# A change to a kernel

A Trainium2 kernel in raw Bass. Each change is traced through the code before it is run; then its result is given, and at the end why.

## The inputs

From the reference program:

~~~python
kernel_name = 'mk_xattn_ffn_d1_seqx_r4_4917d7'
~~~

The reference program's inputs, by name, type and shape:

~~~text
x: float32 [16, 256, 256]
ctx_768: float32 [16, 256, 192]
L0_xattn_w_q: float32 [256, 1024]
L0_xattn_w_k: float32 [192, 1024]
L0_xattn_w_v: float32 [192, 1024]
L0_xattn_w_o: float32 [1024, 256]
L0_xattn_b_o: float32 [256]
L0_ffn_router_w: float32 [256, 8]
L0_ffn_router_b: float32 [8]
L0_ffn_w1: float32 [8, 256, 1024]
L0_ffn_b1: float32 [8, 1024]
L0_ffn_w2: float32 [8, 1024, 256]
L0_ffn_b2: float32 [8, 256]
~~~

## The kernel

This version passes the check below. Parts that the changes do not touch are left out, as marked.

~~~python
from contextlib import ExitStack
import concourse.bass as bass
from concourse import mybir
F32 = mybir.dt.float32
F32R = mybir.dt.float32r
BF16 = mybir.dt.bfloat16
I32 = mybir.dt.int32
ALU = mybir.AluOpType
ACT = mybir.ActivationFunctionType
AX = mybir.AxisListType
P = 128
B, S, D = 16, 256, 256
CD = 192
HD = 64
INNER = 1024
PAIRS = INNER // P
ST = S // P
DC = D // P
NE, HID = 8, 1024
HC = HID // P
N = B * S
CAP = -(-N * 5 // (NE * 4))
ET = CAP // P
EPS = 1e-5
SCALE = HD ** -0.5
BIG = 65536.0
ID, GATE = D, D + 1
ROW = D + 1 + NE
HALF = CAP // 2
PERIODS = B * PAIRS // 2
PER_B = PAIRS // 2
UNITS = 4
XRING = 4
TURNS = -(-ET // 2)
TURN_AFTER = (3, 5, 7)
WSPLITS = 4
SPLITS = [(0, 0, 256), (1, 0, 256), (0, 256, 512), (1, 256, 512), (0, 512, 1024), (1, 512, 1024)]
VSPLITS = [(2, 0, 512), (2, 512, 1024), (3, 0, 512), (3, 512, 1024)]
assert CAP == ET * P and CAP % 2 == 0 and HALF <= 512
def timeline():
    def steps(names, n):
        return [(name, n) for name in names.split()]
    xt, q, k = "xt xt_hi xt_lo", "q q_hi q_lo", "k k_hi k_lo"
    half = ("inv0 norm0 norm1", "inv1 norm2 norm3")
# ... lines 45 to 125 left out
def w_piece(w, cut):
    n = w.shape[1] // (WSPLITS // 2)
    return w[:, cut * n:(cut + 1) * n, :]
TIMELINE = timeline()
WORK_BANKS = 3
TURN_BANK = (4, 0, 1, 4)
APART = {("x2t", B - 2): 2, ("logits", B - 2): 3, ("pos", B - 2): 4, ("logits", B - 1): 4}
GATHER = ((2, 3), (0, 1))
UP_BANK = (6, 2)
WORKS = [(s.removesuffix("_most"), n) for s, n in TIMELINE
         if s in ("xt", "q", "k", "v", "pv", "o_most", "x2t", "logits", "pos")
         or s == "o" and n < ST * (B - 1)]
WORKS = [w for w in WORKS if w not in APART]
WORK_READ = {"xt": "xt_lo", "q": "q_lo", "k": "k_lo", "v": "v_sb", "pv": "a_lo", "o": "x2", "x2t": "x2t_sb",
             "logits": "biased", "pos": "slots"}
def build(nc, x, ctxt, wq, wk, wv, wo, bo, rw, rb, w1, b1, w2, b2, out):
    es = ExitStack()
    with es:
        sems = {}
        def sem(name):
            if name not in sems:
                sems[name] = es.enter_context(nc.semaphore("s_" + name))
            return sems[name]
        def sb(stack, name, shape, dt=F32):
            return stack.enter_context(nc.sbuf_tensor(name, [P, *shape], dt))
        psum = es.enter_context(nc.psum_tensor("psum", [P, 8, 512], F32))
        table = nc.dram_tensor("slot_table", [NE * CAP, ROW], F32, kind="Internal").ap()
        ident = sb(es, "ident", [P])
# ... lines 154 to 207 left out
        before = sb(rest, "before", [NE], BF16)
# ... lines 209 to 212 left out
        late = es.enter_context(ExitStack())
        w1r, w2r = sb(late, "w1r", [DC, HID]), sb(late, "w2r", [HC, D])
        w1h, w1l, w2h, w2l = [], [], [], []
        for r in range(2):
            w1h.append(sb(late, f"w1h{r}", [DC, HID], F32R))
            w1l.append(sb(late, f"w1l{r}", [DC, HID], F32R))
            w2h.append(sb(late, f"w2h{r}", [HC, D], F32R))
            w2l.append(sb(late, f"w2l{r}", [HC, D], F32R))
        hidh, hidl = (sb(late, n, [HC, CAP], F32R) for n in ("hidh", "hidl"))
        hid = sb(late, "hid", [2, CAP])
        bufh, bufl = (sb(late, n, [2, DC, CAP], F32R) for n in ("bufh", "bufl"))
        rows = sb(late, "rows", [2, ET, ROW])
        rowi = sb(late, "rowi", [2, ET], I32)
        y = sb(late, "y", [2, ET, D])
        b2_all = sb(late, "b2_all", [NE, D])
        flat = lambda t: t.rearrange("p a b s -> p (a b s)") if len(t.shape) == 4 else t
        spread_hi = [xth[:, h, :, :] for h in range(2)]
        spread_lo = [xtl[:, h, :, :] for h in range(2)]
        onehot = [[flat(a[:, :, :, :])[:, 0:CAP] for a in pair] for pair in ((qh, ql), (kh, kl))]
        numbers_i, numbers = v[:, 0, 0, 0:CAP].bitcast(I32), v[:, 0, 1, 0:CAP]
        base_rows = prob[:, 0, :, :, :].rearrange("p u t s -> p (u t s)")[:, 0:ET * D]\
# ... lines 234 to 236 left out
        vraw = [flat(prob[:, 1, 0:2, :, :]), flat(v[:, 1, 1, :])]
        def piece(which, lo, hi, place):
            if which == 3:
                half, part = lo // 512, slice(lo // P, hi // P)
                return wo_raw[:, half, :, :], woh[:, part, :], wol[:, part, :]
            return (place.rearrange("p (k n) -> p k n", k=2), (wqh, wkh, wvh)[which][:, :, lo:hi],
                    (wql, wkl, wvl)[which][:, :, lo:hi])
        def pieces(at):
            return piece(*SPLITS[at], raw[at])
        def vpieces(at):
            return piece(*VSPLITS[at], vraw[at % 2])
        out_rows = out
        block = es.enter_context(nc.Block())
        def all_scattered(eng):
            for r in range(3):
                eng.wait_ge(sem(f"scatter{r}"), 16 * 2 * ST * ((B + 2 - r) // 3))
        def all_stored(eng):
            eng.wait_ge(sem("spare_clear"), 16)
            for r in range(2):
                eng.wait_ge(sem(f"x2_out{r}"), 16 * B // 2)
        def rows_ready(eng, e):
            if e == 0:
                eng.wait_ge(sem("rows_first"), 16)
            else:
                eng.wait_ge(sem(f"rows_in{e % 2}"), 16 * ((e + 1) // 2))
        @block.sync
        def _(sp):
            def load_x(b):
                if b >= XRING:
                    sp.wait_ge(sem("x2"), ST * (b - XRING + 1))
                sp.dma_start(xin[:, b % XRING, :, :], x[b].rearrange("(t p) d -> p t d", p=P))\
                  .then_inc(sem(f"x_in{b % XRING}"), 16)
            def load_ctx(b):
                if b >= 2:
                    sp.wait_ge(sem("ctx"), b - 1)
                cols = slice(b * S, (b + 1) * S)
                sp.dma_start(c0[:, b % 2, :], ctxt[0:P, cols]).then_inc(sem(f"ctx_in{b % 2}"), 16)
                for h in range(2):
                    sp.dma_start(c1[h * HD:(h + 1) * HD, b % 2, :], ctxt[P:CD, cols])\
                      .then_inc(sem(f"ctx_in{b % 2}"), 16)
            def load_piece(which, lo, hi, dst, done):
                w = (wq, wk, wv, wo)[which]
                if which == 0:
                    sp.dma_start(dst, w[:, lo:hi].rearrange("(k p) n -> p k n", p=P)).then_inc(sem(done), 16)
                elif which == 3:
                    sp.dma_start(dst, w[lo:hi, :].rearrange("(k p) n -> p k n", p=P)).then_inc(sem(done), 16)
                else:
                    sp.dma_start(dst[:, 0, :], w[0:P, lo:hi]).then_inc(sem(done), 16)
                    for h in range(2):
                        sp.dma_start(dst[h * HD:(h + 1) * HD, 1, :], w[P:CD, lo:hi]).then_inc(sem(done), 16)
            def load_split(at):
                load_piece(*SPLITS[at], pieces(at)[0], f"w_in{at}")
            def load_vsplit(at):
                load_piece(*VSPLITS[at], vpieces(at)[0], f"v_in{at}")
# ... lines 291 to 314 left out
            sp.dma_start(out_rows[N:N + CAP, :].rearrange("(s p) w -> p s w", p=P),
                         blank[:, :, 0:D]).then_inc(sem("spare_clear"), 16)
            def load_w(e):
                if e >= 1:
                    sp.wait_ge(sem("wsplit_hi"), WSPLITS * e)
                    sp.wait_ge(sem("wsplit_lo"), WSPLITS * e)
                sp.dma_start(w1r[:, :, :], w1[e].rearrange("(k p) n -> p k n", p=P)).then_inc(sem("w1_in"), 16)
                sp.dma_start(w2r[:, :, :], w2[e].rearrange("(k p) n -> p k n", p=P)).then_inc(sem("w2_in"), 16)
            def load_rows(e):
                if e == 0:
                    sp.dma_start(rows[:, 0, :, D:ROW], table[0:CAP, D:ROW].rearrange("(s p) w -> p s w", p=P))\
                      .then_inc(sem("rows_first"), 16)
                    return
                if e >= 2:
                    sp.wait_ge(sem("y"), ET * (e - 1))
                sp.dma_start(rows[:, e % 2, :, :],
                             table[e * CAP:(e + 1) * CAP, :].rearrange("(s p) w -> p s w", p=P))\
                  .then_inc(sem(f"rows_in{e % 2}"), 16)
            def load_base():
                for r in range(3):
                    sp.wait_ge(sem(f"scatter{r}"), 16 * 2 * ST * ((B - r) // 3))
                sp.wait_ge(sem("turn"), UNITS * (PERIODS - 1))
                sp.dma_start(base_rows, table[0:CAP, 0:D].rearrange("(s p) w -> p s w", p=P))\
                  .then_inc(sem("base_in"), 16)
            for b in range(B):
                if b + 3 < B:
                    load_ctx(b + 3)
# ... lines 342 to 358 left out
            for e in range(2, NE):
                load_w(e)
                if e + 1 < NE:
                    load_rows(e + 1)
            sp.wait_ge(sem("added"), 16 * ET * NE)
        @block.gpsimd
        def _(pool):
            done = [0]
            def link(ins):
                done[0] += 1
                ins.then_inc(sem("pool"), 1)
                pool.wait_ge(sem("pool"), done[0])
            def link_as(name, ins):
                ins.then_inc(sem(name), 1)
                told[name] = told.get(name, 0) + 1
                pool.wait_ge(sem(name), told[name])
# ... lines 375 to 405 left out
            def vsplit(w):
                pool.wait_ge(sem(f"v_in{w}"), 48 if VSPLITS[w][0] == 2 else 16)
                whole, head, rest_ = vpieces(w)
                link(pool.tensor_copy(head, whole))
                pool.tensor_tensor(rest_, whole, head.bitcast(F32), ALU.subtract).then_inc(sem("vsplit"), 1)
            def split_w(piece):
                part, cut = divmod(piece, WSPLITS // 2)
                pool.wait_ge(sem("wsplit_hi"), piece + 1)
                pool.tensor_tensor(w_piece((w1l, w2l)[part][0], cut), w_piece((w1r, w2r)[part], cut),
                                   w_piece((w1h, w2h)[part][0], cut).bitcast(F32), ALU.subtract)\
                    .then_inc(sem("wsplit_lo"), 1)
            def residual(b):
                pool.wait_ge(sem("const_in"), 48)
                pool.wait_ge(sem("ln1"), b + 1)
                for t in range(ST):
                    link_as("residual", pool.tensor_tensor(xin[:, b % XRING, t, :], xin[:, b % XRING, t, :],
                                                           bo_all[:, :], ALU.add))
# ... lines 423 to 438 left out
            def iota():
                pool.wait_ge(sem("pv"), PERIODS - PER_B)
                link(pool.iota(numbers_i, pattern=[[1, CAP]], base=1, channel_multiplier=0))
                link_as("iota", pool.tensor_copy(numbers, numbers_i))
            def row_lo(b):
                at = b - (B - 2)
                pool.wait_ge(sem("row_hi"), at + 1)
                link_as("row_lo", pool.tensor_tensor(spread_lo[at], row[:, b % 3, :, 0:D], spread_hi[at].bitcast(F32),
                                                     ALU.subtract))
# ... lines 448 to 488 left out
                pool.wait_ge(sem("rowi"), e + 1)
# ... lines 490 to 498 left out
        def _(pe):
            work = {w: n for n, w in enumerate(WORKS)}
            def bank(stage, n):
                if (stage, n) in APART:
                    pe.wait_ge(sem("exp"), UNITS * PERIODS)
                    pe.wait_ge(sem("probt"), UNITS * PERIODS - 1)
                    return psum[:, APART[stage, n], :]
                at = work[stage, n]
                if at >= WORK_BANKS:
                    s, m = WORKS[at - WORK_BANKS]
                    pe.wait_ge(sem(WORK_READ[s]), m + 1)
                return psum[:, 5 + at % WORK_BANKS, :]
            def products(dst, terms):
                for j, (lhs, rhs) in enumerate(terms):
                    mm = pe.matmul(dst, lhs, rhs, start=(j == 0), stop=(j == len(terms) - 1))
                return mm
            def warm(at):
                for j in range(at):
                    pe.transpose(psum[:, 4, j % 4 * P:(j % 4 + 1) * P], ident[:, :], ident[:, :])
            def xt(b):
                dst = bank("xt", b)
                pe.wait_ge(sem("ln1"), b + 1)
                for k in range(DC):
                    for t in range(ST):
                        mm = pe.transpose(dst[:, k * S + t * P:k * S + (t + 1) * P],
                                          xn[:, t, k * P:(k + 1) * P], ident[:, :])
                mm.then_inc(sem("xt"), 1)
            def q(n):
                b, dst = n // 4, bank("q", n)
                pe.wait_ge(sem("xt_lo"), b + 1)
                if n <= 2:
                    pe.wait_ge(sem("split_lo"), 2 * n + 1)
                for cc in range(2):
                    cols = slice((n % 4 * 2 + cc) * P, (n % 4 * 2 + cc + 1) * P)
                    mm = products(dst[:, cc * S:(cc + 1) * S],
                                  [(w[:, k, cols], a[:, b % 2, k, :]) for k in range(DC)
                                   for w, a in ((wqh, xth), (wqh, xtl), (wql, xth))])
                mm.then_inc(sem("q"), 1)
# ... lines 537 to 548 left out
            def v_(n):
                b, half, t = n // 4, n % 4 // 2, n % 2
                dst = bank("v", n)
                pe.wait_ge(sem("ctx"), b + 1)
                if n in (0, 2):
                    pe.wait_ge(sem("vsplit"), 1 if n == 0 else 2)
                cols, tt = slice(half * 512, half * 512 + 512), slice(t * P, (t + 1) * P)
                products(dst, [(c0h[:, b % 2, tt], wvh[:, 0, cols]), (c0l[:, b % 2, tt], wvh[:, 0, cols]),
                               (c0h[:, b % 2, tt], wvl[:, 0, cols]), (c1s[:, b % 2, tt], wvh[:, 1, cols]),
                               (c1s[:, b % 2, tt], wvl[:, 1, cols])]).then_inc(sem("v"), 1)
# ... lines 559 to 617 left out
            def o_most(n):
                o(n, range(PAIRS - 2))
            def o_(n):
                o(n, range(PAIRS - 2, PAIRS) if n >= ST * (B - 1) else range(PAIRS))
            def x2t_(b):
                dst = bank("x2t", b)
                pe.wait_ge(sem("ln2"), b + 1)
                for k in range(DC):
                    for t in range(ST):
                        mm = pe.transpose(dst[:, k * S + t * P:k * S + (t + 1) * P],
                                          row[:, b % 3, t, k * P:(k + 1) * P], ident[:, :])
                mm.then_inc(sem("x2t"), 1)
            def logits_of(dst, t):
                for k in range(DC):
                    for h in range(2):
                        r = slice(h * HD, (h + 1) * HD)
                        mm = pe.matmul(dst[r, t * NE:(t + 1) * NE], x2t[:, k, t * P + h * HD:t * P + (h + 1) * HD],
                                       rwt[:, k, :], start=(k == 0), stop=(k == DC - 1))
                return mm
            def logits(b):
                dst = bank("logits", b)
                pe.wait_ge(sem("x2t_sb"), b + 1)
                for t in range(ST):
                    mm = logits_of(dst, t)
                mm.then_inc(sem("logits"), 1)
            def x2t_part(n):
                b, t = divmod(n, ST)
                pe.wait_ge(sem("centered"), t + 1)
                pe.wait_ge(sem("probt"), UNITS * PERIODS - 1)
                for k in range(DC):
                    mm = pe.transpose(psum[:, t, k * P:(k + 1) * P], row[:, b % 3, t, k * P:(k + 1) * P], ident[:, :])
                mm.then_inc(sem("x2t_part"), 1)
            def logits_part(n):
                b, t = divmod(n, ST)
                dst = bank("logits", b) if t == 0 else psum[:, APART["logits", b], :]
                pe.wait_ge(sem("x2t_part_sb"), t + 1)
                pe.wait_ge(sem("slots"), b)
                mm = logits_of(dst, t)
                if t == ST - 1:
                    mm.then_inc(sem("logits"), 1)
# ... lines 658 to 683 left out
            def pos(b):
                dst = bank("pos", b)
                pe.wait_ge(sem("chosen"), b + 1)
                products(dst[:, 0:NE], [(upto[:, :], chosen[:, 0, :]), (ones[:, :], before[:, :])])
                products(dst[:, NE:2 * NE], [(upto[:, :], chosen[:, 1, :]), (ones[:, :], chosen[:, 0, :]),
                                             (ones[:, :], before[:, :])]).then_inc(sem("pos"), 1)
            pe.wait_ge(sem("ident"), 1)
            steps = dict(warm=warm, xt=xt, q=q, k=k, v=v_, scores=scores, pv=pv, o=o_, o_most=o_most, x2t=x2t_, logits=logits, pos=pos,
                         x2t_part=x2t_part, logits_part=logits_part, base=base, spread=spread,
                         turn0=lambda m: turn(m, 0), turn1=lambda m: turn(m, 1), turn2=lambda m: turn(m, 2),
                         turn3=lambda m: turn(m, 3))
            for stage, n in TIMELINE:
                if stage in steps:
                    steps[stage](n)
            def turn_rows(e, u):
                rows_ready(pe, e)
                at = TURNS * (e - 1) + u
                pe.wait_ge(sem("buf_lo"), max(2, at + 1))
                for s in range(2 * u, min(2 * u + 2, ET)):
                    for kk in range(DC):
                        col = (s - 2 * u) * D + kk * P
                        mm = pe.transpose(psum[:, at % 2, col:col + P],
                                          rows[:, e % 2, s, kk * P:(kk + 1) * P], ident[:, :])
                mm.then_inc(sem("turn_rows"), 1)
            def up(e):
                r = e % 2
                pe.wait_ge(sem("buf_lo"), 2 + TURNS * e if e else 1)
                pe.wait_ge(sem("wsplit_lo"), WSPLITS * e + WSPLITS // 2)
                for j in range(HC):
                    at = HC * e + j
                    if at >= 2:
                        pe.wait_ge(sem("gelu"), at - 1)
                    cols = slice(j * P, (j + 1) * P)
                    for half in range(2):
                        hs = slice(half * HALF, (half + 1) * HALF)
                        if at == 0 and half == 1:
                            pe.wait_ge(sem("buf_lo"), 2)
                        mm = products(psum[:, UP_BANK[at % 2] + half, 0:HALF],
                                      [(w[:, kk, cols], a[:, r, kk, hs]) for kk in range(DC)
                                       for w, a in ((w1h[r], bufh), (w1h[r], bufl), (w1l[r], bufh))])
                    mm.then_inc(sem("up"), 1)
                    if 1 <= e < NE - 1 and j in TURN_AFTER:
                        turn_rows(e + 1, TURN_AFTER.index(j))
            def down(e):
                r = e % 2
                pe.wait_ge(sem("wsplit_lo"), WSPLITS * (e + 1))
                for s in range(ET):
                    at = ET * e + s
                    if at >= 2:
                        pe.wait_ge(sem("y"), at - 1)
                    ss = slice(s * P, (s + 1) * P)
                    dst = psum[:, 4 + at % 2, 0:D]
                    for j in range(HC):
                        if s == 0:
                            pe.wait_ge(sem("hid_lo"), HC * e + j + 1)
                        for m, (a, w) in enumerate(((hidh, w2h[r]), (hidh, w2l[r]), (hidl, w2h[r]))):
                            mm = pe.matmul(dst, a[:, j, ss], w[:, j, :], start=(j == 0 and m == 0),
                                           stop=(j == HC - 1 and m == 2))
                    mm.then_inc(sem("down"), 1)
                    if e == 0 and s < TURNS:
                        turn_rows(1, s)
            for e in range(NE):
                up(e)
                down(e)
        @block.scalar
        def _(act):
            copy = lambda dst, src, **kw: act.activation(dst, src, ACT.Copy, **kw)
            def work_bank(stage, n):
                if (stage, n) in APART:
                    return psum[:, APART[stage, n], :]
                return psum[:, 5 + WORKS.index((stage, n)) % WORK_BANKS, :]
            def split(w):
                act.wait_ge(sem(f"w_in{w}"), 48 if SPLITS[w][0] in (1, 2) else 16)
                whole, head, _ = pieces(w)
                copy(head, whole).then_inc(sem("split_hi"), 1)
            def xt(b):
                act.wait_ge(sem("xt"), b + 1)
                if b >= 2:
                    act.wait_ge(sem("q"), 4 * (b - 1))
                copy(xth[:, b % 2, :, :], work_bank("xt", b).rearrange("p (k s) -> p k s", k=DC))\
                    .then_inc(sem("xt_hi"), 1)
            def q(n):
                act.wait_ge(sem("q"), n + 1)
                if n >= 2:
                    act.wait_ge(sem("scores"), 4 * (n - 1))
                copy(qh[:, n % 2, :, :], work_bank("q", n).rearrange("p (c s) -> p c s", c=2), scale=SCALE)\
                    .then_inc(sem("q_hi"), 1)
            def k(n):
                act.wait_ge(sem("k"), n + 1)
                if n >= 2:
                    act.wait_ge(sem("scores"), 4 * (n - 1))
                copy(kh[:, n % 2, :, :], work_bank("k", n).rearrange("p (c s) -> p c s", c=2))\
                    .then_inc(sem("k_hi"), 1)
            def v_(n):
                b, half, t = n // 4, n % 4 // 2, n % 2
                act.wait_ge(sem("v"), n + 1)
                if n <= 4:
                    act.wait_ge(sem("split_lo"), (1, 2, 3, 4, 6)[n])
                if n == 5:
                    act.wait_ge(sem("vsplit"), 2)
                if b >= 2:
                    act.wait_ge(sem("pv"), PER_B * (b - 1))
                copy(v[:, b % 2, t, half * 512:half * 512 + 512], work_bank("v", n)).then_inc(sem("v_sb"), 1)
            def exps(m, u):
                act.wait_ge(sem("max"), UNITS * m + u + 1)
                if m == 1 and u == 0:
                    act.wait_ge(sem("vsplit"), 1)
                if m >= 2:
                    act.wait_ge(sem("turn"), UNITS * (m - 2) + u + 1)
                for qb in range(ST):
                    last = act.activation(prob[:, m % 2, u, qb, :], psum[:, u, qb * S:(qb + 1) * S], ACT.Exp,
                                          bias=negmax[:, m % 2, u, qb:qb + 1],
                                          accum_out=total[:, m % 2, u, qb:qb + 1])
                last.then_inc(sem("exp"), 1)
            def turn(m, u):
                act.wait_ge(sem("turn"), UNITS * m + u + 1)
                if m == 1 and u == 0:
                    act.wait_ge(sem("split_lo"), 5)
                if m >= 2:
                    act.wait_ge(sem("pv"), m - 1)
                copy(probt[:, m % 2, u, :, :], psum[:, TURN_BANK[u], :].rearrange("p (k s) -> p k s", k=ST))\
                    .then_inc(sem("probt"), 1)
            def pv(m):
                b, c = divmod(2 * m, PAIRS)
                act.wait_ge(sem("pv"), m + 1)
                if m == PER_B:
                    act.wait_ge(sem("vsplit"), 4)
                if b >= 2:
                    act.wait_ge(sem("o"), ST * (b - 1))
                copy(ah[:, b % 2, c:c + 2, :], work_bank("pv", m).rearrange("p (c s) -> p c s", c=2))\
                    .then_inc(sem("a_hi"), 1)
            def x2t_(b):
                act.wait_ge(sem("x2t"), b + 1)
                if b >= 1:
                    act.wait_ge(sem("logits"), b)
                copy(x2t[:, :, :], work_bank("x2t", b).rearrange("p (k s) -> p k s", k=DC))\
                    .then_inc(sem("x2t_sb"), 1)
            def x2t_part(n):
                b, t = divmod(n, ST)
                act.wait_ge(sem("x2t_part"), t + 1)
                act.wait_ge(sem("logits"), b)
                copy(x2t[:, :, t * P:(t + 1) * P], psum[:, t, 0:DC * P].rearrange("p (k s) -> p k s", k=DC))                    .then_inc(sem("x2t_part_sb"), 1)
            def scale(b):
                act.wait_ge(sem("ln2_rstd"), b + 1)
                act.wait_ge(sem("x2t_part"), ST)
                for t in range(ST):
                    last = act.activation(row[:, b % 3, t, 0:D], row[:, b % 3, t, 0:D], ACT.Copy,
                                          scale=rstd["ln2"][:, t:t + 1])
                last.then_inc(sem("ln2"), 1)
            def row_hi(b):
                act.wait_ge(sem("ln2"), b + 1)
                act.wait_ge(sem("q"), PERIODS)
                copy(spread_hi[b - (B - 2)], row[:, b % 3, :, 0:D]).then_inc(sem("row_hi"), 1)
            def gate(b):
                act.wait_ge(sem("shifted"), b + 1)
                act.activation(lexp[:, :, :], lshift[:, :, :], ACT.Exp).then_inc(sem("gate_exp"), 1)
            def split_w(e, piece):
                r, part, cut = e % 2, *divmod(piece, WSPLITS // 2)
                if e == 0:
                    act.wait_ge(sem(("k", "v")[part]), (PERIODS, 4 * B)[part])
                act.wait_ge(sem(("w1_in", "w2_in")[part]), 16 * (e + 1))
                if e >= 2:
                    act.wait_ge(sem("down"), ET * (e - 1))
                if e == 1 and piece == 0:
                    act.wait_ge(sem("slots"), B)
                    all_scattered(act)
                    all_stored(act)
                copy(w_piece((w1h, w2h)[part][r], cut), w_piece((w1r, w2r)[part], cut))\
                    .then_inc(sem("wsplit_hi"), 1)
# ... lines 853 to 857 left out
                         copy2=lambda m: turn(m, 2), copy3=lambda m: turn(m, 3))
            for stage, n in TIMELINE:
                if stage in steps:
                    steps[stage](n)
            def gathered(half):
                act.wait_ge(sem("spread"), half + 1)
                for kk in range(DC):
                    last = copy(bufh[:, 0, kk, half * HALF:(half + 1) * HALF], psum[:, GATHER[half][kk], 0:HALF])
                last.then_inc(sem("buf_hi"), 1)
            def turn_rows(e, u):
                at, s0, s1 = TURNS * (e - 1) + u, 2 * u, min(2 * u + 2, ET)
                act.wait_ge(sem("turn_rows"), at + 1)
                if e >= 2:
                    act.wait_ge(sem("up"), HC * (e - 1))
                src = psum[:, at % 2, :].rearrange("p (s k c) -> p k s c", k=DC, c=P)
                for kk in range(DC):
                    last = copy(bufh[:, e % 2, kk, s0 * P:s1 * P].rearrange("p (s c) -> p s c", c=P),
                                src[:, kk, 0:s1 - s0, :])
                last.then_inc(sem("buf_hi"), 1)
            for half in range(2):
                gathered(half)
            act.wait_ge(sem("b1_in"), 16)
            for e in range(NE):
                for j in range(HC):
                    at = HC * e + j
                    act.wait_ge(sem("up"), at + 1)
                    if at >= 2:
                        act.wait_ge(sem("hid_lo"), at - 1)
                    act.activation(hid[:, at % 2, :].rearrange("p (a s) -> p a s", a=2),
                                   psum[:, UP_BANK[at % 2]:UP_BANK[at % 2] + 2, 0:HALF], ACT.Gelu,
                                   bias=b1t[:, e, j:j + 1]).then_inc(sem("gelu"), 1)
                    if 1 <= e < NE - 1 and j in TURN_AFTER:
                        turn_rows(e + 1, TURN_AFTER.index(j))
                if e + 1 < NE:
                    for piece in range(WSPLITS):
                        split_w(e + 1, piece)
                        if e == 0 and piece < TURNS:
                            turn_rows(1, piece)
        @block.vector
        def _(dve):
            done = [0]
            def link(ins):
                done[0] += 1
                ins.then_inc(sem("dve"), 1)
                dve.wait_ge(sem("dve"), done[0])
            def work_bank(stage, n):
                if (stage, n) in APART:
                    return psum[:, APART[stage, n], :]
                return psum[:, 5 + WORKS.index((stage, n)) % WORK_BANKS, :]
            def rest_of(dst, whole, head):
                return dve.tensor_tensor(dst, whole, head.bitcast(F32), ALU.subtract)
            def ln_stats(which, n, src):
                if n >= 1:
                    dve.wait_ge(sem(f"{which}_rstd"), n)
                for t in range(ST):
                    last = dve.bn_stats(stats[:, t, :], src(t))
                link(last)
                for t in range(ST):
                    last = dve.bn_aggr(mean_var[which][:, t, :], stats[:, t, :])
                last.then_inc(sem(f"{which}_var"), 1)
            def ln_apply(which, n, src, dst):
                dve.wait_ge(sem(f"{which}_rstd"), n + 1)
                for t in range(ST):
                    last = dve.tensor_scalar(dst(t), src(t), mean_var[which][:, t, 0:1], rstd[which][:, t:t + 1],
                                             ALU.subtract, ALU.mult)
                last.then_inc(sem(which), 1)
            def split(w):
                dve.wait_ge(sem("split_hi"), w + 1)
                whole, head, rest_ = pieces(w)
                rest_of(rest_, whole, head).then_inc(sem("split_lo"), 1)
            def ln1_stats(b):
                dve.wait_ge(sem(f"x_in{b % XRING}"), 16 * (b // XRING + 1))
                ln_stats("ln1", b, lambda t: xin[:, b % XRING, t, :])
            def ln1(b):
                if b >= 1:
                    dve.wait_ge(sem("xt"), b)
                ln_apply("ln1", b, lambda t: xin[:, b % XRING, t, :], lambda t: xn[:, t, :])
            def xt(b):
                dve.wait_ge(sem("xt_hi"), b + 1)
                rest_of(xtl[:, b % 2, :, :], work_bank("xt", b).rearrange("p (k s) -> p k s", k=DC),
                        xth[:, b % 2, :, :]).then_inc(sem("xt_lo"), 1)
            def q(n):
                dve.wait_ge(sem("q_hi"), n + 1)
                dve.scalar_tensor_tensor(ql[:, n % 2, :, :], work_bank("q", n).rearrange("p (c s) -> p c s", c=2),
                                         SCALE, qh[:, n % 2, :, :].bitcast(F32), ALU.mult, ALU.subtract)\
                   .then_inc(sem("q_lo"), 1)
            def k(n):
                dve.wait_ge(sem("k_hi"), n + 1)
                rest_of(kl[:, n % 2, :, :], work_bank("k", n).rearrange("p (c s) -> p c s", c=2),
                        kh[:, n % 2, :, :]).then_inc(sem("k_lo"), 1)
            def maxima(m, u):
                dve.wait_ge(sem("scores"), UNITS * m + u + 1)
                dve.tensor_reduce(negmax[:, m % 2, u, :], psum[:, u, :].rearrange("p (q s) -> p q s", q=ST),
                                  AX.X, ALU.max, negate=True).then_inc(sem("max"), 1)
            def inverse(m, half):
                dve.wait_ge(sem("exp"), UNITS * m + 2 * (half + 1))
                dve.reciprocal(invtot[:, m % 2, 2 * half:2 * half + 2, :], total[:, m % 2, 2 * half:2 * half + 2, :])\
                   .then_inc(sem("inv"), 1)
            def norm(m, u):
                dve.wait_ge(sem("inv"), 2 * m + u // 2 + 1)
                for qb in range(ST):
                    last = dve.tensor_scalar(prob[:, m % 2, u, qb, :], prob[:, m % 2, u, qb, :],
                                             invtot[:, m % 2, u, qb:qb + 1], None, ALU.mult)
                last.then_inc(sem("norm"), 1)
            def pv(m):
                b, c = divmod(2 * m, PAIRS)
                dve.wait_ge(sem("a_hi"), m + 1)
                if m == PER_B:
                    dve.wait_ge(sem("table_clear"), 16 * NE)
                    dve.wait_ge(sem("spare_clear"), 16)
                rest_of(al[:, b % 2, c:c + 2, :], work_bank("pv", m).rearrange("p (c s) -> p c s", c=2),
                        ah[:, b % 2, c:c + 2, :]).then_inc(sem("a_lo"), 1)
            def o(n):
                b, t = divmod(n, ST)
                dve.wait_ge(sem("o"), n + 1)
                if t == 0:
                    dve.wait_ge(sem("residual"), ST * (b + 1))
                    if b >= 2:
                        dve.wait_ge(sem(f"x2_out{b % 2}"), 16 * (b // 2))
                dve.tensor_tensor(x2[:, b % 2, t, :], work_bank("o", n)[:, 0:D], xin[:, b % XRING, t, :], ALU.add)\
                   .then_inc(sem("x2"), 1)
            def ln2_stats(b):
                dve.wait_ge(sem("x2"), ST * (b + 1))
                ln_stats("ln2", b, lambda t: x2[:, b % 2, t, :])
            def stat(n):
                b, t = divmod(n, ST)
                dve.wait_ge(sem("x2"), n + 1)
                dve.wait_ge(sem("ln2_rstd"), b)
                link(dve.bn_stats(stats[:, t, :], x2[:, b % 2, t, :]))
                dve.bn_aggr(mean_var["ln2"][:, t, :], stats[:, t, :]).then_inc(sem("stat"), 1)
            def center(n):
                b, t = divmod(n, ST)
                dve.wait_ge(sem("stat"), t + 1)
                dve.wait_ge(sem(f"scatter{b % 3}"), 16 * 2 * ST * (b // 3))
                dve.tensor_scalar(row[:, b % 3, t, 0:D], x2[:, b % 2, t, :], mean_var["ln2"][:, t, 0:1], None,
                                  ALU.subtract).then_inc(sem("centered"), 1)
            def ln2(b):
                if b >= 3:
                    dve.wait_ge(sem(f"scatter{b % 3}"), 16 * 2 * ST * (b // 3))
                ln_apply("ln2", b, lambda t: x2[:, b % 2, t, :], lambda t: row[:, b % 3, t, 0:D])
# ... lines 998 to 1012 left out
            def shift(b):
                dve.wait_ge(sem("biased"), b + 1)
                link(dve.tensor_reduce(lmax[:, :], logit[:, :, :], AX.X, ALU.max))
                dve.tensor_tensor(lshift[:, :, :], logit[:, :, :], lmax[:, :].unsqueeze(2).to_broadcast([P, ST, NE]),
                                  ALU.subtract).then_inc(sem("shifted"), 1)
            def gate(b):
                dve.wait_ge(sem("gate_exp"), b + 1)
                link(dve.tensor_reduce(lsum[:, :], lexp[:, :, :], AX.X, ALU.add))
                link(dve.reciprocal(linv[:, :], lsum[:, :]))
                dve.tensor_tensor(gates[:, :, :], lexp[:, :, :],
                                  linv[:, :].unsqueeze(2).to_broadcast([P, ST, NE]), ALU.mult)\
                   .then_inc(sem("gates"), 1)
            def compare(b):
                dve.wait_ge(sem("biased"), b + 1)
                shape = [P, ST, NE, NE]
                other = logit[:, :, :].unsqueeze(2).to_broadcast(shape)
                own = logit[:, :, :].unsqueeze(3).to_broadcast(shape)
                for t in range(ST):
                    dve.tensor_tensor(above[:, t], other[:, t], own[:, t], ALU.is_gt)
                    last = dve.tensor_tensor(equal[:, t], other[:, t], own[:, t], ALU.is_equal)
                last.then_inc(sem("compared"), 1)
            def rank_(b):
                shape = [P, ST, NE, NE]
                dve.wait_ge(sem("compared"), b + 1)
                link(dve.tensor_tensor(equal[:, :, :, :], equal[:, :, :, :],
                                       lower[:, :, :].unsqueeze(1).to_broadcast(shape), ALU.mult))
                link(dve.tensor_tensor(above[:, :, :, :], above[:, :, :, :], equal[:, :, :, :], ALU.add))
                link(dve.tensor_reduce(rank[:, :, :], above[:, :, :, :], AX.X, ALU.add))
                dve.tensor_scalar(chosen[:, :, :], rank[:, :, :], 2.0, None, ALU.is_lt).then_inc(sem("chosen"), 1)
            def slot_(b):
                dve.wait_ge(sem("pos"), b + 1)
                count = work_bank("pos", b)[:, 0:ST * NE].rearrange("p (t e) -> p t e", t=ST)
                dve.tensor_tensor(slot[:, :, :], count, slot0[:, :].unsqueeze(1).to_broadcast([P, ST, NE]), ALU.add)
                dve.scalar_tensor_tensor(valid[:, :, :], count, float(CAP), chosen[:, :, :], ALU.is_le, ALU.mult)\
                   .then_inc(sem("slots"), 1)
            def high(b):
                dve.wait_ge(sem("slots"), b + 1)
                dve.scalar_tensor_tensor(highkey[:, :, :], slot[:, :, :], 1.0, valid[:, :, :], ALU.add, ALU.mult)\
                   .then_inc(sem("high"), 1)
            def onehot_(b):
                at = b - (B - 2)
                dve.wait_ge(sem("high"), at + 1)
                dve.wait_ge(sem("scores"), UNITS * PERIODS)
                dve.wait_ge(sem("iota"), 1)
                for t in range(ST):
                    last = dve.tensor_scalar(onehot[at][t], numbers, highkey[:, t, 0:1], None, ALU.is_equal)
                last.then_inc(sem("onehot"), 1)
            def keys(b):
                dve.wait_ge(sem("slots"), b + 1)
# ... lines 1062 to 1067 left out
                if b < B - 2:
                    last = dve.scalar_tensor_tensor(highkey[:, :, :], slot[:, :, :], 1.0, valid[:, :, :], ALU.add,
                                                    ALU.mult)
                last.then_inc(sem("keys"), 1)
            def pick_(b):
                dve.wait_ge(sem("keys"), b + 1)
# ... lines 1074 to 1081 left out
                dve.tensor_copy(picki[:, b % 3, :, :], pick[:, :, :]).then_inc(sem("picks"), 1)
            def split_w(e, piece):
                r, part, cut = e % 2, *divmod(piece, WSPLITS // 2)
                dve.wait_ge(sem("wsplit_hi"), WSPLITS * e + piece + 1)
                rest_of(w_piece((w1l, w2l)[part][r], cut), w_piece((w1r, w2r)[part], cut),
                        w_piece((w1h, w2h)[part][r], cut)).then_inc(sem("wsplit_lo"), 1)
            steps = dict(split_lo=split, ln1=ln1, xt_lo=xt, w_rest=lambda piece: split_w(0, piece), q_lo=q, k_lo=k, max0=lambda m: maxima(m, 0), max1=lambda m: maxima(m, 1),
                         max2=lambda m: maxima(m, 2), max3=lambda m: maxima(m, 3), a_lo=pv, x2add=o,
# ... lines 1090 to 1094 left out
            for stage, n in TIMELINE:
                if stage in steps:
                    steps[stage](n)
            def gathered(half):
                dve.wait_ge(sem("buf_hi"), half + 1)
                for kk in range(DC):
                    part = lambda a: a[:, 0, kk, half * HALF:(half + 1) * HALF]
                    last = rest_of(part(bufl), psum[:, GATHER[half][kk], 0:HALF], part(bufh))
                last.then_inc(sem("buf_lo"), 1)
            def turn_rows(e, u):
                at, s0, s1 = TURNS * (e - 1) + u, 2 * u, min(2 * u + 2, ET)
                dve.wait_ge(sem("buf_hi"), 2 + at + 1)
                src = psum[:, at % 2, :].rearrange("p (s k c) -> p k s c", k=DC, c=P)
                for kk in range(DC):
                    part = lambda a: a[:, e % 2, kk, s0 * P:s1 * P].rearrange("p (s c) -> p s c", c=P)
                    last = rest_of(part(bufl), src[:, kk, 0:s1 - s0, :], part(bufh))
                last.then_inc(sem("buf_lo"), 1)
            def row_numbers(e):
                rows_ready(dve, e)
                if e >= 2:
                    dve.wait_ge(sem("added"), 16 * ET * (e - 1))
                dve.tensor_copy(rowi[:, e % 2, :], rows[:, e % 2, :, ID]).then_inc(sem("rowi"), 1)
            def split_hid(at):
                j = at % HC
                dve.wait_ge(sem("gelu"), at + 1)
                if j == 0 and at:
                    dve.wait_ge(sem("down"), ET * (at // HC))
                dve.tensor_copy(hidh[:, j, :], hid[:, at % 2, :]).then_inc(sem("hid_hi"), 1)
                dve.wait_ge(sem("hid_hi"), at + 1)
                rest_of(hidl[:, j, :], hid[:, at % 2, :], hidh[:, j, :]).then_inc(sem("hid_lo"), 1)
            def weigh(e, s):
                dve.wait_ge(sem("down"), ET * e + s + 1)
                if e >= 2 and s == 0:
                    dve.wait_ge(sem("added"), 16 * ET * (e - 1))
                link(dve.tensor_tensor(y[:, e % 2, s, :], psum[:, 4 + (ET * e + s) % 2, 0:D], b2_all[:, e, :], ALU.add))
                dve.tensor_scalar(y[:, e % 2, s, :], y[:, e % 2, s, :], rows[:, e % 2, s, GATE + e:GATE + e + 1],
                                  None, ALU.mult).then_inc(sem("y"), 1)
            for half in range(2):
                gathered(half)
            pick_(B - 1)
            for e in range(NE):
                for j in range(HC):
                    split_hid(HC * e + j)
                    if 1 <= e < NE - 1 and j in TURN_AFTER:
                        turn_rows(e + 1, TURN_AFTER.index(j))
                row_numbers(e)
                if e == 0:
                    dve.wait_ge(sem("b2_in"), 16)
                for s in range(ET):
                    if e + 1 < NE and s < WSPLITS:
                        split_w(e + 1, s)
                    weigh(e, s)
                    if e == 0 and s < TURNS:
                        turn_rows(1, s)
def kernel(x, ctx_768, L0_xattn_w_q, L0_xattn_w_k, L0_xattn_w_v, L0_xattn_w_o, L0_xattn_b_o,
           L0_ffn_router_w, L0_ffn_router_b, L0_ffn_w1, L0_ffn_b1, L0_ffn_w2, L0_ffn_b2):
    import numpy as np
    import concourse.bacc as bacc
    from concourse.bass_utils import run_bass_kernel_spmd as run
    ins = {
        "x": x,
        "ctxt": np.asarray(ctx_768).reshape(N, CD).T,
        "wq": L0_xattn_w_q, "wk": L0_xattn_w_k, "wv": L0_xattn_w_v, "wo": L0_xattn_w_o, "bo": L0_xattn_b_o,
        "rw": L0_ffn_router_w, "rb": L0_ffn_router_b, "w1": L0_ffn_w1,
        "b1": np.asarray(L0_ffn_b1).reshape(NE, HC, P).transpose(2, 0, 1),
        "w2": L0_ffn_w2, "b2": L0_ffn_b2,
    }
    nc = bacc.Bacc("TRN2", target_bir_lowering=False, num_devices=1)
    arrays, args = {}, []
    for name, a in ins.items():
        a = np.ascontiguousarray(a)
        arrays[f"in_{name}"] = a
        args.append(nc.dram_tensor(f"in_{name}", a.shape, F32, kind="ExternalInput").ap())
    args.append(nc.dram_tensor("out_rows", (N + CAP, D), F32, kind="ExternalOutput").ap())
    build(nc, *args)
    r = run(nc, [arrays], core_ids=[0])
    return r.results[0]["out_rows"][:N].reshape(B, S, D)
~~~

## The check

Each version is built for the chip and then run in the instruction-level simulator with its race detector on. The run must end, and the outputs must be finite and agree with the reference within bounds. A version can fail by a data race, a semaphore race, a deadlock, NaN or inf, wrong values, a read of memory that it has not written, or a refusal by the build. The simulator fills memory that was never written with NaN and refuses most reads of bytes that still belong to an earlier tile. The race detector takes semaphore waits and drains, with what follows from them, as order. Queue order serves between TensorE's matmuls and transposes, except in the row-tile case below; on another engine it does not order a compute instruction's write after an earlier compute instruction's read, whatever the distance. It also counts as data races, when nothing orders them, two engines on one PSUM bank and 32-partition quadrant, reads included; two matmuls from different row tiles of one tiling mode into one bank and quadrant; and two Pool instructions in which different Q7 cores both read or both write the same 16 partitions, the cores being counted from each operand's start partition. A wait on an engine's compute instruction covers its earlier compute instructions. Most reads of SBUF or PSUM bytes last written under another tensor's name are refused, padding included.

## Change 1, to the kernel above

~~~diff
--- before.py
+++ after.py
@@ -31,8 +31,11 @@
 PER_B = PAIRS // 2
 UNITS = 4
 XRING = 4
-TURNS = -(-ET // 2)
-TURN_AFTER = (3, 5, 7)
+SQ = 32
+GROUPS = P // SQ
+SQUARE_AFTER = (1, 2)
+HEAD_AFTER = (3, 4)
+REST_AFTER = (5, 6)
 WSPLITS = 4
 SPLITS = [(0, 0, 256), (1, 0, 256), (0, 256, 512), (1, 256, 512), (0, 512, 1024), (1, 512, 1024)]
 VSPLITS = [(2, 0, 512), (2, 512, 1024), (3, 0, 512), (3, 512, 1024)]
@@ -221,7 +224,9 @@
         hidh, hidl = (sb(late, n, [HC, CAP], F32R) for n in ("hidh", "hidl"))
         hid = sb(late, "hid", [2, CAP])
         bufh, bufl = (sb(late, n, [2, DC, CAP], F32R) for n in ("bufh", "bufl"))
-        rows = sb(late, "rows", [2, ET, ROW])
+        blocks = sb(late, "blocks", [DC, CAP // SQ, SQ])
+        turned = sb(late, "turned", [DC, CAP])
+        rows = sb(late, "rows", [2, ET, ROW - D])
         rowi = sb(late, "rowi", [2, ET], I32)
         y = sb(late, "y", [2, ET, D])
         b2_all = sb(late, "b2_all", [NE, D])
@@ -321,15 +326,21 @@
                 sp.dma_start(w1r[:, :, :], w1[e].rearrange("(k p) n -> p k n", p=P)).then_inc(sem("w1_in"), 16)
                 sp.dma_start(w2r[:, :, :], w2[e].rearrange("(k p) n -> p k n", p=P)).then_inc(sem("w2_in"), 16)
             def load_rows(e):
-                if e == 0:
-                    sp.dma_start(rows[:, 0, :, D:ROW], table[0:CAP, D:ROW].rearrange("(s p) w -> p s w", p=P))\
-                      .then_inc(sem("rows_first"), 16)
-                    return
+                done = "rows_first" if e == 0 else f"rows_in{e % 2}"
                 if e >= 2:
                     sp.wait_ge(sem("y"), ET * (e - 1))
                 sp.dma_start(rows[:, e % 2, :, :],
-                             table[e * CAP:(e + 1) * CAP, :].rearrange("(s p) w -> p s w", p=P))\
-                  .then_inc(sem(f"rows_in{e % 2}"), 16)
+                             table[e * CAP:(e + 1) * CAP, D:ROW].rearrange("(s p) w -> p s w", p=P))\
+                  .then_inc(sem(done), 16)
+                if e == 0:
+                    return
+                if e >= 2:
+                    sp.wait_ge(sem("turned"), DC * (e - 1))
+                squares = table[e * CAP:(e + 1) * CAP, 0:D].rearrange("(c i) (k g j) -> k g i c j", i=SQ, k=DC, g=GROUPS)
+                for k in range(DC):
+                    for g in range(GROUPS):
+                        sp.dma_start(blocks[g * SQ:(g + 1) * SQ, k, :, :], squares[k, g])\
+                          .then_inc(sem(f"blocks_in{k}"), 16)
             def load_base():
                 for r in range(3):
                     sp.wait_ge(sem(f"scatter{r}"), 16 * 2 * ST * ((B - r) // 3))
@@ -695,19 +706,9 @@
             for stage, n in TIMELINE:
                 if stage in steps:
                     steps[stage](n)
-            def turn_rows(e, u):
-                rows_ready(pe, e)
-                at = TURNS * (e - 1) + u
-                pe.wait_ge(sem("buf_lo"), max(2, at + 1))
-                for s in range(2 * u, min(2 * u + 2, ET)):
-                    for kk in range(DC):
-                        col = (s - 2 * u) * D + kk * P
-                        mm = pe.transpose(psum[:, at % 2, col:col + P],
-                                          rows[:, e % 2, s, kk * P:(kk + 1) * P], ident[:, :])
-                mm.then_inc(sem("turn_rows"), 1)
             def up(e):
                 r = e % 2
-                pe.wait_ge(sem("buf_lo"), 2 + TURNS * e if e else 1)
+                pe.wait_ge(sem("buf_lo"), 2 + DC * e if e else 1)
                 pe.wait_ge(sem("wsplit_lo"), WSPLITS * e + WSPLITS // 2)
                 for j in range(HC):
                     at = HC * e + j
@@ -722,8 +723,6 @@
                                       [(w[:, kk, cols], a[:, r, kk, hs]) for kk in range(DC)
                                        for w, a in ((w1h[r], bufh), (w1h[r], bufl), (w1l[r], bufh))])
                     mm.then_inc(sem("up"), 1)
-                    if 1 <= e < NE - 1 and j in TURN_AFTER:
-                        turn_rows(e + 1, TURN_AFTER.index(j))
             def down(e):
                 r = e % 2
                 pe.wait_ge(sem("wsplit_lo"), WSPLITS * (e + 1))
@@ -740,8 +739,6 @@
                             mm = pe.matmul(dst, a[:, j, ss], w[:, j, :], start=(j == 0 and m == 0),
                                            stop=(j == HC - 1 and m == 2))
                     mm.then_inc(sem("down"), 1)
-                    if e == 0 and s < TURNS:
-                        turn_rows(1, s)
             for e in range(NE):
                 up(e)
                 down(e)
@@ -864,16 +861,11 @@
                 for kk in range(DC):
                     last = copy(bufh[:, 0, kk, half * HALF:(half + 1) * HALF], psum[:, GATHER[half][kk], 0:HALF])
                 last.then_inc(sem("buf_hi"), 1)
-            def turn_rows(e, u):
-                at, s0, s1 = TURNS * (e - 1) + u, 2 * u, min(2 * u + 2, ET)
-                act.wait_ge(sem("turn_rows"), at + 1)
+            def head_rows(e, k):
+                act.wait_ge(sem("turned"), DC * (e - 1) + k + 1)
                 if e >= 2:
                     act.wait_ge(sem("up"), HC * (e - 1))
-                src = psum[:, at % 2, :].rearrange("p (s k c) -> p k s c", k=DC, c=P)
-                for kk in range(DC):
-                    last = copy(bufh[:, e % 2, kk, s0 * P:s1 * P].rearrange("p (s c) -> p s c", c=P),
-                                src[:, kk, 0:s1 - s0, :])
-                last.then_inc(sem("buf_hi"), 1)
+                copy(bufh[:, e % 2, k, :], turned[:, k, :]).then_inc(sem("buf_hi"), 1)
             for half in range(2):
                 gathered(half)
             act.wait_ge(sem("b1_in"), 16)
@@ -886,13 +878,13 @@
                     act.activation(hid[:, at % 2, :].rearrange("p (a s) -> p a s", a=2),
                                    psum[:, UP_BANK[at % 2]:UP_BANK[at % 2] + 2, 0:HALF], ACT.Gelu,
                                    bias=b1t[:, e, j:j + 1]).then_inc(sem("gelu"), 1)
-                    if 1 <= e < NE - 1 and j in TURN_AFTER:
-                        turn_rows(e + 1, TURN_AFTER.index(j))
+                    if 1 <= e < NE - 1 and j in HEAD_AFTER:
+                        head_rows(e + 1, HEAD_AFTER.index(j))
                 if e + 1 < NE:
                     for piece in range(WSPLITS):
                         split_w(e + 1, piece)
-                        if e == 0 and piece < TURNS:
-                            turn_rows(1, piece)
+                        if e == 0 and 1 <= piece <= DC:
+                            head_rows(1, piece - 1)
         @block.vector
         def _(dve):
             done = [0]
@@ -1101,19 +1093,20 @@
                     part = lambda a: a[:, 0, kk, half * HALF:(half + 1) * HALF]
                     last = rest_of(part(bufl), psum[:, GATHER[half][kk], 0:HALF], part(bufh))
                 last.then_inc(sem("buf_lo"), 1)
-            def turn_rows(e, u):
-                at, s0, s1 = TURNS * (e - 1) + u, 2 * u, min(2 * u + 2, ET)
-                dve.wait_ge(sem("buf_hi"), 2 + at + 1)
-                src = psum[:, at % 2, :].rearrange("p (s k c) -> p k s c", k=DC, c=P)
-                for kk in range(DC):
-                    part = lambda a: a[:, e % 2, kk, s0 * P:s1 * P].rearrange("p (s c) -> p s c", c=P)
-                    last = rest_of(part(bufl), src[:, kk, 0:s1 - s0, :], part(bufh))
-                last.then_inc(sem("buf_lo"), 1)
+            def square_rows(e, k):
+                dve.wait_ge(sem(f"blocks_in{k}"), 16 * GROUPS * e)
+                if e >= 2:
+                    dve.wait_ge(sem("buf_lo"), 2 + DC * (e - 1))
+                dve.transpose(turned[:, k, :], blocks[:, k, :, :].rearrange("p c j -> p (c j)"))\
+                   .then_inc(sem("turned"), 1)
+            def rest_rows(e, k):
+                dve.wait_ge(sem("buf_hi"), 2 + DC * (e - 1) + k + 1)
+                rest_of(bufl[:, e % 2, k, :], turned[:, k, :], bufh[:, e % 2, k, :]).then_inc(sem("buf_lo"), 1)
             def row_numbers(e):
                 rows_ready(dve, e)
                 if e >= 2:
                     dve.wait_ge(sem("added"), 16 * ET * (e - 1))
-                dve.tensor_copy(rowi[:, e % 2, :], rows[:, e % 2, :, ID]).then_inc(sem("rowi"), 1)
+                dve.tensor_copy(rowi[:, e % 2, :], rows[:, e % 2, :, ID - D]).then_inc(sem("rowi"), 1)
             def split_hid(at):
                 j = at % HC
                 dve.wait_ge(sem("gelu"), at + 1)
@@ -1127,7 +1120,7 @@
                 if e >= 2 and s == 0:
                     dve.wait_ge(sem("added"), 16 * ET * (e - 1))
                 link(dve.tensor_tensor(y[:, e % 2, s, :], psum[:, 4 + (ET * e + s) % 2, 0:D], b2_all[:, e, :], ALU.add))
-                dve.tensor_scalar(y[:, e % 2, s, :], y[:, e % 2, s, :], rows[:, e % 2, s, GATE + e:GATE + e + 1],
+                dve.tensor_scalar(y[:, e % 2, s, :], y[:, e % 2, s, :], rows[:, e % 2, s, GATE - D + e:GATE - D + e + 1],
                                   None, ALU.mult).then_inc(sem("y"), 1)
             for half in range(2):
                 gathered(half)
@@ -1135,8 +1128,10 @@
             for e in range(NE):
                 for j in range(HC):
                     split_hid(HC * e + j)
-                    if 1 <= e < NE - 1 and j in TURN_AFTER:
-                        turn_rows(e + 1, TURN_AFTER.index(j))
+                    if 1 <= e < NE - 1 and j in SQUARE_AFTER:
+                        square_rows(e + 1, SQUARE_AFTER.index(j))
+                    if 1 <= e < NE - 1 and j in REST_AFTER:
+                        rest_rows(e + 1, REST_AFTER.index(j))
                 row_numbers(e)
                 if e == 0:
                     dve.wait_ge(sem("b2_in"), 16)
@@ -1144,8 +1139,11 @@
                     if e + 1 < NE and s < WSPLITS:
                         split_w(e + 1, s)
                     weigh(e, s)
-                    if e == 0 and s < TURNS:
-                        turn_rows(1, s)
+                    if e == 0 and s == 1:
+                        for k in range(DC):
+                            square_rows(1, k)
+                    if e == 0 and 2 <= s < 2 + DC:
+                        rest_rows(1, s - 2)
 def kernel(x, ctx_768, L0_xattn_w_q, L0_xattn_w_k, L0_xattn_w_v, L0_xattn_w_o, L0_xattn_b_o,
            L0_ffn_router_w, L0_ffn_router_b, L0_ffn_w1, L0_ffn_b1, L0_ffn_w2, L0_ffn_b2):
     import numpy as np
~~~

### Trace

1. The diff in order.
   - Constants: `TURNS` and `TURN_AFTER` go; `SQ=32`, `GROUPS=4`, `SQUARE_AFTER`, `HEAD_AFTER` and `REST_AFTER` come.
   - SBUF: `blocks [2,20,32]` and `turned [2,640]` are added; `rows` shrinks to `[2,5,9]`.
   - SP `load_rows`: `rows` takes only `D:ROW`; eight DMAs per expert fill `blocks` on `blocks_in0` and `blocks_in1`.
   - PE: `turn_rows` goes, with its use of banks 0 and 1; `up` waits `2 + DC * e`.
   - ACT: `head_rows` copies `turned` into `bufh`.
   - DVE: `square_rows` transposes `blocks` into `turned`; `rest_rows` writes `bufl`; the indices into `rows` drop by `D`.

2. Space. `CAP` = 4096*5/32 = 640, `ET` = 5, `DC` = 2. Old `rows` held 2*5*265*4 = 10600 bytes. New: 5120 + 5120 + 2*5*9*4 = 360, again 10600. The total and the addresses of `rowi`, `y` and `b2_all` are unchanged, barring padding.

3. Aliasing. The `late` tensors may lie over earlier ones; the allocation lines are left out. Inside the old `rows` range, `blocks` is now fully written at `load_rows(1)`, where slot 0's columns 0:256 formerly waited for `load_rows(2)`. Could a live earlier tensor be hit? The table reads need every scatter. The last scatter depends on `pick_(B - 1)`, which DVE runs after both `gathered` calls, hence after PE's spread. Earlier compute is therefore behind it. The exact SP waits before `load_rows(0)` and `load_rows(1)` are left out. The old writes already touched the region at strides of 1060 bytes and its whole second half, so any large tensor there had to be dead. No printed line shows a conflict.

4. Is the data map right? `squares[k, g]` has shape `[i=32, c=20, j=32]`, matching `blocks[g*32:(g+1)*32, k, :, :]`. So `blocks[32g+i, k, c, j]` = table row 32c+i, column 128k+32g+j. The Trainium skill's VectorE page says its transpose works on independent 32×32 blocks. Thus `turned[32g+j, k, 32c+i]` receives that value: partition = feature within chunk k, column = slot. Slot 639, feature 255: c=19, i=31, k=1, g=3, j=31 gives `turned[127,1,639]`. This is the layout `up` reads from `bufh[:, r, kk, hs]`.

5. Operand rules. The DMA's destination steps partitions through dim 0 only, with 32 partitions, and each run is 32 floats. There are 640 runs per DMA, far below 65,535 per engine. The transpose reads `[128, 640]` contiguous fp32 in SBUF and writes the same shape, both dimensions divisible by 32, with one input. The skill does not say whether the builder limits the dtype of that transpose; fp32 is left as the residual risk. `head_rows` is an ACT copy from fp32 to F32R and `rest_rows` a two-input SBUF subtract starting at partition 0, both forms already legal.

6. `blocks_in{k}` counts. Four DMAs of 16 give 64 per expert, and `dve.wait_ge(sem(f"blocks_in{k}"), 16 * GROUPS * e)` asks 64, 128, ..., 448. Can increments of the next expert stand in? Expert e's DMAs are issued after `turned >= DC * (e - 1)`: for e=2, 2, so both transposes of expert 1 passed their 64. Every wait needs the full total, never a part. The same `turned` wait orders the overwrite of `blocks` behind its readers.

7. `turned` hazards. For e=2, `square_rows` waits `buf_lo >= 4`, which is the two gathers plus both `rest_rows(1, k)`. Those waited on `buf_hi`, raised after ACT's copy read `turned`. Both readers are covered; for e=7 the value is 14 = 2+12. `rest_rows` reads DVE's own transpose output: its `buf_hi` wait follows ACT's wait on `turned`, so a completed increment orders it.

8. `bufh` and `bufl` slots. `head_rows(e, k)` for e>=2 waits `up >= 8(e-1)`, the end of `up(e-2)`, the last reader of that slot. `rest_rows` inherits this through `buf_hi`: e=1 waits 3 and 4, e=2 waits 5 and 6, e=7 waits 15 and 16. `up(1)` waits `buf_lo` 4, `up(7)` 16. The increments are 2 + 2*7 = 16, which agrees.

9. Can expert 0's tail deadlock? DVE s=0 and s=1 need `wsplit_hi` 5 and 6, which ACT raises at pieces 0 and 1. ACT then stops in `head_rows(1,0)` for `turned >= 1`, while DVE finishes `weigh(0,1)` and issues both transposes. ACT proceeds to piece 2, raising 7, then `head_rows(1,1)` and piece 3. DVE s=2 needs 7, then `buf_hi` 3; s=3 needs 8, then `buf_hi` 4. All are supplied earlier on the other queue. PE's down tiles need `y` from the previous weighs only.

10. A middle expert, e=1. DVE squares after j=1 and 2, needing `load_rows(2)`: `y >= 5` and `turned >= 2`, both met in expert 0. ACT heads after j=3 and 4; `up >= 8` is past. DVE rests after j=5 and 6 need heads already queued before gelu 5. The gelu for j=3 needs `hid_lo` of j=1, raised before the first square. No cycle appears.

11. SP order, middle and last. `load_w(2)` needs eight splits, which expert 0's tail finishes. `load_rows(3)` needs `y >= 10` and `turned >= 4`, the latter from expert 1's j=1 and 2. For `load_rows(7)`: `y >= 30`, `turned >= 12`, supplied by the end of expert 5. Its consumer is expert 6 at j=1, after those weighs on DVE's queue. The chain closes.

12. Removed waits. PE's `rows_ready` and `buf_lo` waits guarded its own reads of `rows` and its writes to banks 0 and 1, no longer touched there. `UP_BANK` uses 6, 7, 2, 3 and down uses 4, 5. Banks 2 and 3 are first reused at `at == 1`, after `buf_lo >= 2` at `at == 0`, half 1. Down still waits on `y`.

13. `rows` reads. Column `ID - D` = 0 and `GATE - D + e` = 1..8 lie inside nine columns, filled whole by DMA. `rows_first` and `rows_in` counts stay as `rows_ready` expects. Reload of a slot waits `y >= 5(e-1)`, past the last `weigh` of e-2; `row_numbers` precedes it on DVE. `blocks` is written on all 128 partitions by four groups before its first read.

14. Weighing. No fault followed from the printed lines. The riskiest new access is DVE overwriting the single `turned` buffer while ACT might still read it, closed by `dve.wait_ge(sem("buf_lo"), 2 + DC * (e - 1))`. Unresolved remain the hidden allocation overlap and the transpose's dtype rule. The forecast is a pass.

Verdict before the run: it passes the check (chance of passing: 82 in 100).

### Result

The version passed the check. It also gave the right result on a Trainium2 chip.

## Why change 1 passed

A near version failed with a semaphore race:

~~~text
SemaphoreRace: DVE (I-17451) waits for semaphore $136 s_blocks_in >= 192, which can be met by SP (I-240) (incremented it to 144), SP (I-241) (incremented it to 160), SP (I-242) (incremented it to 176), SP (I-243) (incremented it to 192) and also by SP (I-244) (incremented it to 208), SP (I-245) (incremented it to 224), SP (I-246) (incremented it to 240), SP (I-247) (incremented it to 256): on hardware the wait may pass after either.
~~~

From that version to this one:

~~~diff
--- before.py
+++ after.py
@@ -341,5 +341,5 @@
                     for g in range(GROUPS):
                         sp.dma_start(blocks[g * SQ:(g + 1) * SQ, k, :, :], squares[k, g])\
-                          .then_inc(sem("blocks_in"), 16)
+                          .then_inc(sem(f"blocks_in{k}"), 16)
             def load_base():
                 for r in range(3):
@@ -1095,5 +1095,5 @@
                 last.then_inc(sem("buf_lo"), 1)
             def square_rows(e, k):
-                dve.wait_ge(sem("blocks_in"), 16 * GROUPS * (DC * (e - 1) + k + 1))
+                dve.wait_ge(sem(f"blocks_in{k}"), 16 * GROUPS * e)
                 if e >= 2:
                     dve.wait_ge(sem("buf_lo"), 2 + DC * (e - 1))
~~~

The easiest place to break is the count that tells DVE a chunk of `blocks` has landed. For each expert after expert 0 SP issues eight DMAs in one burst: four for `k` = 0, then four for `k` = 1, with no wait between the two groups. The passing version gives each chunk its own semaphore: `.then_inc(sem(f"blocks_in{k}"), 16)` against `dve.wait_ge(sem(f"blocks_in{k}"), 16 * GROUPS * e)`. Only four DMAs, 64 in all, can be in flight on one count, and the wait asks for all of them. The next expert's four are issued behind `sp.wait_ge(sem("turned"), DC * (e - 1))`, so they cannot fill it.

The near version put all eight on `blocks_in`. At `e` = 2, `k` = 0 its wait was 64 * (2 + 0 + 1) = 192. Expert 1 leaves 128; I-240 to I-243 take it to 192, and I-244 to I-247, likely chunk 1's four DMAs, take it to 256. Increments from chunk 1 can therefore meet a wait meant for chunk 0.

The rule comes from the message and from the Trainium skill's DMA page: DMAs in flight that share a semaphore can fill each other's count, and nothing orders DMAs across the 16 engines. The near version on a chip: not run.

The trace in hindsight. The forecast was right. Step 6 decided it: it asked whether later increments could stand in, found 64 per expert on each `blocks_in{k}` and closed reuse with the `turned` wait. It weighed only the next expert's DMAs, not the sibling chunk's, which is where the near version failed; its words "Every wait needs the full total, never a part" hold because of the per-chunk semaphore. The final step ranked the `turned` overwrite as riskiest; that access is closed as stated. Step 1's "eight DMAs per expert" leaves out that `load_rows(0)` returns before issuing any. The pass and the chip run settle the open doubts of steps 3 and 5: the hidden allocation overlap and the fp32 transpose. The first rested on left-out lines.

To carry over. When one transfer is cut into several DMAs whose parts are consumed separately, check that every increment on the semaphore that a wait does not count is ordered after that wait or after the increments that it counts; otherwise giving each part its own, as here, is a cure.
